# A change to a kernel

A Trainium2 kernel in raw Bass. Each change is traced through the code before it is run; then its result is given, and at the end why.

## The inputs

The reference program's inputs, by name, type and shape:

~~~text
x: float32 [8, 256, 256]
ctx_1024: float32 [8, 256, 256]
fside_Bx1xSxS2_0: float32 [8, 1, 256, 256]
L0_attn_in_proj_w: float32 [256, 1288]
L0_attn_conv_weight: float32 [768, 1, 4]
L0_attn_conv_bias: float32 [768]
L0_attn_dt_bias: float32 [8]
L0_attn_A_log: float32 [8]
L0_attn_D_param: float32 [8]
L0_attn_norm_weight: float32 [512]
L0_attn_out_proj_w: float32 [512, 256]
L0_xattn_Wq: float32 [1024, 256]
L0_xattn_Wk: float32 [1024, 256]
L0_xattn_Wv: float32 [1024, 256]
L0_xattn_Wo: float32 [256, 1024]
L0_ffn_g1: float32 [256]
L0_ffn_g2: float32 [256]
L0_ffn_wq: float32 [256, 256]
L0_ffn_wk: float32 [256, 64]
L0_ffn_wv: float32 [256, 64]
L0_ffn_wo: float32 [256, 256]
L0_ffn_gate: float32 [256, 4]
L0_ffn_w1: float32 [4, 256, 768]
L0_ffn_w2: float32 [4, 768, 256]
L0_ffn_w3: float32 [4, 256, 768]
~~~

## The kernel

This version passes the check below. Parts that the changes do not touch are left out, as marked.

~~~python
from contextlib import ExitStack
import numpy as np
import concourse.bass as bass
from concourse import mybir
F32 = mybir.dt.float32
I32 = mybir.dt.int32
FR = mybir.dt.float32r
ALU = mybir.AluOpType
ACT = mybir.ActivationFunctionType
AX_X = mybir.AxisListType.X
P = 128
B, S, D = 8, 256, 256
# ... lines 13 to 16 left out
GN = GT * P
QT = S // P
DI, NST, NH, HD, TAPS = 512, 128, 8, 64, 4
# ... lines 20 to 26 left out
AH, AKV, AD = 16, 4, 16
REP = AH // AKV
AQKV = (AH + 2 * AKV) * AD
RMS_EPS = 1.1920928955078125e-07
NE, HID = 4, 3 * D
# ... lines 32 to 38 left out
NT = TOK // P
# ... lines 40 to 55 left out
def rope_tables():
    inv = (1.0 / np.float32(10000.0) ** (np.arange(0, AD, 2, dtype=np.float32) / np.float32(AD))).astype(np.float32)
# ... lines 58 to 79 left out
    def link(self, ins):
        self.then(ins)
        self.sync()
# ... lines 83 to 98 left out
    ch.link(dve.scalar_tensor_tensor(out=out, in0=q, scalar=-FIRST_TERM, in1=scaled, op0=ALU.add, op1=ALU.mult))
# ... lines 100 to 102 left out
    ch.link(dve.scalar_tensor_tensor(out=q, in0=q, scalar=1.0 / 0.375 ** 2, in1=t, op0=ALU.mult, op1=ALU.mult))
    ch.link(dve.scalar_tensor_tensor(out=p, in0=q, scalar=-10.0 / 3, in1=q, op0=ALU.add, op1=ALU.mult))
    ch.link(dve.scalar_tensor_tensor(out=out, in0=p, scalar=5.0, in1=out, op0=ALU.add, op1=ALU.mult))
# ... lines 106 to 128 left out
def part_high(act, out, psum, scale=None):
    if scale is None:
        return act.activation(out, psum, ACT.Copy)
    return act.activation(out, psum, ACT.Identity, scale=scale)
def part_low(dve, out, psum, high, scale=None):
    return dve.scalar_tensor_tensor(out=out, in0=psum, scalar=1.0 if scale is None else scale,
                                    in1=high.bitcast(F32), op0=ALU.mult, op1=ALU.subtract)
# ... lines 136 to 142 left out
def load_weights(nc, ctx, I, W, RAWS, K, XN, ps, stored):
# ... lines 144 to 149 left out
    with ExitStack() as own:
        st, mv, rstd, nt = (own.enter_context(nc.sbuf_tensor(f"w_{n}", shape, F32)) for n, shape in
# ... lines 152 to 214 left out
        ins = split_matmul(pe, bank[:], [x[:, k, t * P:(t + 1) * P] for x in context],
                           [w[:, k, half * 512:(half + 1) * 512] for w in W["wv"]], k == 0, k == KD - 1)
# ... lines 217 to 227 left out
        ins = split_matmul(pe, bank[0:NH, :], [w[:, k, PROJ - NH:PROJ] for w in W["win"]],
                           (K["uh"][:, k, :], K["ul"][:, k, :]), k == 0, k == KD - 1)
# ... lines 230 to 233 left out
        ins = split_matmul(pe, bank[:], [w[:, k, w0:w0 + P] for w in W["win"]],
                           (K["uh"][:, k, :], K["ul"][:, k, :]), k == 0, k == KD - 1)
# ... lines 236 to 238 left out
        ins = split_matmul(pe, bank[:], (K["uh"][:, k, t * P:(t + 1) * P], K["ul"][:, k, t * P:(t + 1) * P]),
                           [w[:, k, 0:DI] for w in W["win"]], k == 0, k == KD - 1)
    return ins
def stage_mamba(nc, ctx, g, I, W, RAWS, K, XN, XG, CX, ps, s, w, last):
    with ExitStack() as own:
        def sb(name, shape, dt=F32):
            return own.enter_context(nc.sbuf_tensor(f"a_{name}{g}", shape, dt))
# ... lines 246 to 268 left out
        upto, after = K["const"][:, C_UPTO:C_UPTO + P], K["const"][:, C_AFTER:C_AFTER + P]
        AHEAD = 2 if g else 0
# ... lines 271 to 429 left out
        def _(act):
# ... lines 431 to 440 left out
            for n in range(CT + 1):
                if n < CT:
# ... lines 443 to 447 left out
                    act.activation(cv[:, n % 3, :], J[n % 2][:], ACT.Identity, bias=K["tapb"][:, f:f + 1],
                                   scale=K["taps"][:, f, TAPS - 1:TAPS]).then_inc(s["conv_begun"], 1)
                if g and n == CT:
                    act.wait_ge(s["logits_ready"], 1)
                    act.activation(K["logits"][:, (g - 1) * GT:g * GT, :], T[1][:, 0:GT * NE].rearrange("p (t e) -> p t e", e=NE),
                                   ACT.Copy).then_inc(s["logits_copied"], 1)
# ... lines 454 to 456 left out
                if n >= 1:
                    act.wait_ge(s["conv_done"], n)
                    act.activation(xs[:, ORDER[n - 1], :], cv[:, (n - 1) % 3, :], ACT.Silu, scale=2.0).then_inc(s["conv_silu"], 1)
                if 2 <= n < GT + 2:
                    t = n - 2
                    if t >= AHEAD:
                        act.wait_ge(s["z_projected"], t + 1 - AHEAD)
                    act.activation(zg[:, t, :], ZB[t][:], ACT.Silu).then_inc(s["z_gated"], 1)
            def high(t):
                act.wait_ge(s["y_turned"], t + 1)
                part_high(act, yh[:, t].rearrange("p k n -> p (k n)"), T[t % 2][:]).then_inc(s["y_high"], 1)
            def squares(t):
# ... lines 469 to 471 left out
                act.activation(sq, y[:, t % 2, :], ACT.Square, accum_out=ss[:, t:t + 1]).then_inc(s["y_squares"], 1)
            def split_high(i):
                n, k = SPLIT[i]
                act.wait_ge(*((w["wout_scaled"], 1) if n == "wout" else (w[f"{n}_in"], 16)))
                act.activation(piece_of(W[n][0], n, k, SIZE[n]), piece_of(RAWS[n], n, k, SIZE[n]),
                               ACT.Copy).then_inc(w["mamba_high"], 1)
# ... lines 478 to 496 left out
            act.activation(context_high[:], CX[0][:].rearrange("p k n -> p (k n)"), ACT.Copy).then_inc(s["context_high"], 1)
# ... lines 498 to 500 left out
        def _(dve):
# ... lines 502 to 516 left out
            def split_low(i):
                n, k = SPLIT[i]
                dve.wait_ge(w["mamba_high"], i + 1)
                dve.tensor_tensor(piece_of(W[n][1], n, k, SIZE[n]), piece_of(RAWS[n], n, k, SIZE[n]),
                                  piece_of(W[n][0], n, k, SIZE[n]).bitcast(F32), ALU.subtract).then_inc(w["mamba_low"], 1)
# ... lines 522 to 531 left out
            dve.reciprocal(den[:], den[:]).then_inc(s["den_inverted"], 1)
            for n in range(2, CT):
                convolve(n)
            def heads(ap):
# ... lines 536 to 538 left out
            def front(t):
# ... lines 540 to 549 left out
                dve.tensor_tensor(heads(xd[:, t % 2, :]), heads(T[t % 2][:]), wide(dt[:, t, :]), ALU.mult).then_inc(s["x_times_dt"], 1)
# ... lines 551 to 561 left out
            def mid(t):
                dve.wait_ge(s["z_gated"], t + 1)
                dve.wait_ge(s["y_product"], t + 1)
                if t >= 2:
                    dve.wait_ge(s["y_turned"], t - 1)
                    dve.wait_ge(s["y_squares"], t - 1)
                if t % QT:
                    dve.wait_ge(s["state_product"], t // QT + 1)
                    dve.wait_ge(s["chunk_decays_exp"], t + 1)
                    dve.tensor_tensor(heads(yo), heads(YO[:]), wide(dec[:, t, :]), ALU.mult).then_inc(s["state_part"], 1)
# ... lines 572 to 576 left out
            def low(t):
                dve.wait_ge(s["y_high"], t + 1)
                part_low(dve, yl[:, t].rearrange("p k n -> p (k n)"), T[t % 2][:],
                         yh[:, t].rearrange("p k n -> p (k n)")).then_inc(s["y_low"], 1)
            for i in range(GT + 1):
                if i < GT:
                    if i == 0:
# ... lines 584 to 588 left out
                        dve.wait_ge(last["stored"], 32)
# ... lines 590 to 602 left out
            for t in range(GT):
                dve.wait_ge(s["out_projected"], t + 1)
# ... lines 605 to 614 left out
def stage_cross(nc, ctx, g, W, RAWS, K, XN, XG, CX, KL, ps, s, w, last):
    with ExitStack() as own:
        def sb(name, shape, dt=F32):
            return own.enter_context(nc.sbuf_tensor(f"b_{name}{g}", shape, dt))
# ... lines 619 to 629 left out
        AHEAD, PB = 3, 4
        pp = sb("pp", [P, PB, QT, S])
        nm, sums, rc = sb("nm", [P, PB, QT]), sb("sums", [P, PB, QT]), sb("rc", [P, PB, QT])
        pt = sb("pt", [P, 2, 2 * S])
# ... lines 634 to 636 left out
        NU = ET * 2
        NHD = 2 * NU
# ... lines 639 to 643 left out
        def heads(part, j):
# ... lines 645 to 686 left out
        def _(pool):
            def normalise(n):
                pool.wait_ge(s["sums_inverted"], n + 1)
                pool.tensor_tensor(pp[:, n % PB], pp[:, n % PB], rc[:, n % PB].unsqueeze(2).to_broadcast([P, QT, S]),
                                   ALU.mult).then_inc(s["probs_normalised"], 1)
            for n in range(NHD):
                normalise(n)
                if n % 4 == 3 and n // 4 < len(SPLIT):
# ... lines 695 to 697 left out
                    pool.tensor_tensor(piece_of(W[name][1], name, k, SIZE[name]), piece_of(RAWS[name], name, k, SIZE[name]),
                                       piece_of(W[name][0], name, k, SIZE[name]).bitcast(F32),
                                       ALU.subtract).then_inc(w["cross_low"], 1)
        @block.tensor
        def _(pe):
# ... lines 703 to 716 left out
            def scores(n):
# ... lines 718 to 723 left out
                if n >= 2:
                    pe.wait_ge(s["scores_masked"], 2 * (n - 1))
# ... lines 726 to 732 left out
            def turn(n):
                pe.wait_ge(s["probs_normalised"], n + 1)
# ... lines 735 to 743 left out
            def values(u):
# ... lines 745 to 747 left out
                if u >= 2:
                    pe.wait_ge(s["heads_low"], u - 1)
# ... lines 750 to 753 left out
                ins.then_inc(s["values_ready"], 1)
            def project_out(b, k):
                pe.wait_ge(s["heads_low"], 2 * k + b + 1)
# ... lines 757 to 763 left out
                if k == ET - 1:
                    ins.then_inc(s["out_projected"], 1)
# ... lines 766 to 804 left out
        def _(act):
            def place_v(n):
# ... lines 807 to 809 left out
                act.activation(va[:, t, half * 8:half * 8 + 8, :], bank[:].rearrange("p (h d) -> p h d", h=8),
                               ACT.Copy).then_inc(s["v_placed_by_scalar"], 1)
            def place(j, which):
# ... lines 813 to 819 left out
                else:
# ... lines 821 to 823 left out
                    act.activation(kh[:], bank_of(j, which)[:], ACT.Copy).then_inc(s["k_high"], 1)
            def high(u):
                j, b = u // 2, u % 2
                act.wait_ge(s["values_ready"], u + 1)
                if j >= ET // 2:
                    act.wait_ge(s["qk_projected"], projected(ET - 1, 1 if j < ET // 2 + KD else 0))
                act.activation(heads(0, j)[:, b * S:(b + 1) * S], O2[u % 2][:, 0:S], ACT.Copy).then_inc(s["heads_high"], 1)
            def place_probs(n):
                act.wait_ge(s["probs_turned"], n + 1)
                if n >= 2:
                    act.wait_ge(s["values_ready"], n // 2)
                act.activation(pt[:, 0, :], T2[0][:], ACT.Copy).then_inc(s["probs_placed_by_scalar"], 1)
            place_v(0)
            act.wait_ge(s["x_turned"], 1)
            for k in range(KD):
                part_high(act, uh[:, k, :], T2[k][:]).then_inc(s["x_high"], 1)
# ... lines 840 to 848 left out
            for n in range(2 * NU + 4):
                if n < NHD:
                    for qt in range(QT):
                        act.wait_ge(s["scores_masked"], 2 * n + qt + 1)
                        act.activation(pp[:, n % PB, qt, :], pp[:, n % PB, qt, :], ACT.Exp, bias=nm[:, n % PB, qt:qt + 1],
                                       scale=-1.0, accum_out=sums[:, n % PB, qt:qt + 1]).then_inc(s["probs_exp"], 1)
# ... lines 855 to 862 left out
                if n % 4 == 3 and n // 4 < len(SPLIT):
                    i = n // 4
                    name, k = SPLIT[i]
                    act.wait_ge(w[f"{name}_in"], 32 * REP if name == "awo" else 16)
                    act.activation(piece_of(W[name][0], name, k, SIZE[name]), piece_of(RAWS[name], name, k, SIZE[name]),
                                   ACT.Copy).then_inc(w["cross_high"], 1)
        @block.vector
        def _(dve):
# ... lines 871 to 876 left out
            def masked(n):
                b = n // 2 % 2
                dve.wait_ge(s["scores_ready"], n + 1)
                if n >= PB:
                    dve.wait_ge(s["probs_turned"], n - PB + 1)
                for qt in range(QT):
                    dve.tensor_tensor_reduce(out=pp[:, n % PB, qt, :], in0=S2[n % 2][:, qt * S:(qt + 1) * S],
                                             in1=mask[:, b * QT + qt, :], scale=-1.0, scalar=3e38, op0=ALU.add,
                                             op1=ALU.min, accum_out=nm[:, n % PB, qt:qt + 1]).then_inc(s["scores_masked"], 1)
            def invert(n):
                dve.wait_ge(s["probs_exp"], 2 * (n + 1))
                dve.reciprocal(rc[:, n % PB], sums[:, n % PB]).then_inc(s["sums_inverted"], 1)
            def place(n):
                dve.wait_ge(s["probs_turned"], n + 1)
                if n >= 2:
                    dve.wait_ge(s["values_ready"], n // 2)
                dve.tensor_copy(pt[:, 1, :], T2[1][:]).then_inc(s["probs_placed_by_vector"], 1)
            def low(u):
                j, b = u // 2, u % 2
                dve.wait_ge(s["heads_high"], u + 1)
                part_low(dve, heads(1, j)[:, b * S:(b + 1) * S], O2[u % 2][:, 0:S],
                         heads(0, j)[:, b * S:(b + 1) * S]).then_inc(s["heads_low"], 1)
            def place_low(j, which):
# ... lines 900 to 906 left out
                else:
# ... lines 908 to 910 left out
                    part_low(dve, kl[:], bank_of(j, which)[:], kh[:]).then_inc(s["k_low"], 1)
            for k in range(KD):
                dve.wait_ge(s["x_high"], k + 1)
                part_low(dve, ul[:, k, :], T2[k][:], uh[:, k, :]).then_inc(s["x_low"], 1)
# ... lines 915 to 933 left out
            def add(t):
                dve.wait_ge(s["out_projected"], t // QT + 1)
# ... lines 936 to 941 left out
def stage_attention(nc, ctx, g, I, W, K, XN, XG, RAW, rows_of, ps, s, weights_in, last):
    weights, at_rows, at_out = rows_of
    with ExitStack() as own:
        def sb(name, shape, dt=F32):
            return own.enter_context(nc.sbuf_tensor(f"c_{name}{g}", shape, dt))
        if g < NG - 1:
            qv, kv = sb("qv", [P, 2, 2, GN], FR), sb("kv", [P, 2, 2, GN], FR)
        parts = sb("parts", [P, 2 * KD * GN], FR)
        xr = sb("xr", [P, GT, D])
        oh, ol = (x.rearrange("p (k n) -> p k n", k=KD) for x in (parts[:, 0:KD * GN], parts[:, KD * GN:2 * KD * GN]))
# ... lines 952 to 954 left out
        rstd, scale = roots[:, 0], roots[:, 1]
# ... lines 956 to 959 left out
        NR, HALF = AH + AKV, AD // 2
        rot = sb("rot", [P, 2, NR * AD])
        ks = sb("ks", [P, GT, AKV, 2, AD], FR)
        v = sb("v", [P, GT, AKV, 2 * AD])
        if g == NG - 1:
            qv, kv = sb("qv", [P, 2, 2, GN], FR), sb("kv", [P, 2, 2, GN], FR)
        heads = sb("heads", [P, KD, 2, GN], FR)
        qs = heads[:].rearrange("p k b n -> p (k b n)"), parts[:]
# ... lines 968 to 976 stand in the diff
        ident, identr = K["const"][:, C_ID:C_ID + P], K["identr"][:]
        causal = K["const"][:, C_CAUSAL:C_CAUSAL + QT * P]
        BB, SB, TB, OB = ps[0], ps[1:4], ps[4:6], ps[6:8]
        RB = (*SB, OB[0])
        NHD = 2 * AH
        PER = 2 * REP
        NEXT = (NHD - 10, NHD - 6)
        block = own.enter_context(nc.Block())
# ... lines 985 to 990 stand in the diff
            return rot[:, t % 2, x * AH * AD // 2:(x + 1) * AH * AD // 2].rearrange("p (a h d) -> p a h d", a=REP, h=2).unsqueeze(
                2).to_broadcast([P, REP, 2, 2, AD])
        def doubled(x, t):
            at = t * 2 * REP * P
            return qs[x][:, at // 2:at // 2 + REP * P].rearrange("p (a b h c d) -> p a b h c d", a=REP, b=2, h=2, c=2)
        def pair(t, m, a):
            at = (t * REP + m % 2 * 2 + a) * P
            return qs[m // 2][:, at:at + P]
        def rows(a):
            return K["const"][:, C_ROW + a:C_ROW + a + 1]
        def half(t, hf):
# ... lines 1002 to 1011 stand in the diff
            mine = [i for i in range(n + 1) if by_scalar(i) == by_scalar(n)]
            return s["probs_placed_by_scalar" if by_scalar(n) else "probs_placed_by_vector"], len(mine)
        def where(n):
            return n // PER, n % PER // REP, n % REP
        @block.sync
        def _(sp):
            sp.dma_start(XN[:], I["x"][(g + 1) % NG]).then_inc(s["next_x_in"], 16)
            clear(sp, last)
# ... lines 1020 to 1025 left out
                    sp.dma_start(w2[:, e], weights["w2"][e]).then_inc(weights_in, 16)
            sp.wait_ge(s["residual_added"], GT)
            sp.dma_start(at_out[g], XG[:]).then_inc(s["stored"], 16)
            sp.wait_ge(s["h_normed"], GT)
            sp.dma_start(at_rows[g], xr[:]).then_inc(s["stored"], 16)
# ... lines 1031 to 1036 stand in the diff
                pool.wait_ge(s["qk_high"], 3 * t + 1)
                k = rot[:, t % 2, AH * AD:NR * AD].rearrange("p (g d) -> p g d", g=AKV)
                pool.tensor_tensor(ks[:, t, :, 1, :], k, ks[:, t, :, 0, :].bitcast(F32), ALU.subtract).then_inc(s["qk_low"], 1)
                for x in range(2):
# ... lines 1041 to 1050 stand in the diff
            transposes_in(pe, xr, ident, TB, KD, s["y_normed"], s["y_turned"])
            keep_busy(pe, OB[1], K, 10)
            pe.wait_ge(s["y_low"], KD)
            for t in range(GT):
                for k in range(KD):
                    ins = split_matmul(pe, ps[t][:, 0:AQKV], (uh[:, k, t * P:(t + 1) * P], ul[:, k, t * P:(t + 1) * P]),
                                       [w[:, k, :] for w in W["aqkv"]], k == 0, k == KD - 1)
                ins.then_inc(s["qkv_projected"], 1)
            def turn_first(hf):
# ... lines 1060 to 1063 left out
                ins.then_inc(s["k_turned"], 1)
# ... lines 1065 to 1068 left out
            def repeat_first(hf):
                pe.wait_ge(s["k_copied"], hf + 1)
# ... lines 1071 to 1074 left out
            def build(i):
# ... lines 1076 to 1080 left out
                if what == 2:
                    pe.matmul(BB[:], repeated[:, m], kT[:], start=True, stop=True).then_inc(s["built_ready"], 1)
# ... lines 1083 to 1085 left out
                ins.then_inc(s["built_ready"], 1)
            def scores(n):
# ... lines 1088 to 1095 left out
                else:
                    pe.wait_ge(s["scores_masked"], 2 * (n - 2))
                for qt in range(QT):
                    at, w = (b * QT + qt) * P, (qt + 1) * P
                    ins = pe.matmul(SB[n % 3][:, qt * P:qt * P + w], qv[:, m % 2, r // 2, at:at + P],
# ... lines 1101 to 1107 stand in the diff
                    ins = pe.transpose(TB[n % 2][:, i * P:(i + 1) * P], pp[:, n % PB, i * P:(i + 1) * P], ident)
                ins.then_inc(s["probs_turned"], 1)
            def values(u):
# ... lines 1111 to 1125 stand in the diff
                    for t in range(QT):
                        ins = pe.transpose(bank[:, (k * QT + t) * P:(k * QT + t + 1) * P],
                                           src[:, hf * QT + t, k * P:(k + 1) * P], ident)
                ins.then_inc(done, 1)
            pe.wait_ge(s["repeat_set"], 1)
            keep_busy(pe, OB[1], K, 8)
# ... lines 1132 to 1138 left out
            for n in range(1, AHEAD):
                scores(n)
            for n in range(NHD + 1):
                if n + AHEAD < NHD:
                    scores(n + AHEAD)
                if n < NHD:
# ... lines 1145 to 1147 left out
                if n >= 4 and (n - 4) % REP == 0:
                    values((n - 4) // REP)
                if n in NEXT:
                    k = NEXT.index(n)
                    if k == 0:
                        pe.wait_ge(s["built_placed"], 3 * AKV - 3)
                        pe.wait_ge(s["next_normed"], GT)
                    else:
                        pe.wait_ge(s["next_low"], k)
                    for t in range(GT):
# ... lines 1158 to 1164 stand in the diff
                ins.then_inc(s["out_projected"], 1)
            pe.wait_ge(s["scores_masked"], 2 * NHD)
            project(0)
            project(1)
            if g < NG - 1:
                pe.wait_ge(s["next_low"], KD)
# ... lines 1171 to 1173 left out
            if g < NG - 1:
                project_dt(pe, OB[1], K, W)
            pe.wait_ge(s["h_normed"], QT)
# ... lines 1177 to 1180 left out
            else:
                keep_busy(pe, OB[1], K, 12)
            pe.wait_ge(s["h_normed"], GT)
            turn_half(1, xr, TB[0], s["h_turned"])
            if g < NG - 1:
                project_gate(pe, OB[0], 1, K, W).then_inc(s["next_projected"], 1)
                pe.wait_ge(s["next_projected"], 1)
        @block.scalar
        def _(act):
            for k in range(KD):
                act.wait_ge(s["y_turned"], k + 1)
                part_high(act, uh[:, k, :], TB[k][:], K["g1"][:, k:k + 1]).then_inc(s["y_high"], 1)
            def split(t):
                act.wait_ge(s["qk_rotated"], t + 1)
                k = rot[:, t % 2, AH * AD:NR * AD].rearrange("p (g d) -> p g d", g=AKV)
                act.activation(ks[:, t, :, 0, :], k, ACT.Copy).then_inc(s["qk_high"], 1)
                for x in range(2):
                    act.activation(doubled(x, t)[:, :, :, :, 0, :], rotated(x, t), ACT.Copy).then_inc(s["qk_high"], 1)
            def copy_k(hf):
                act.wait_ge(s["k_turned"], hf + 1)
                act.activation(kT[:, cols(hf)], KB[hf][:, 0:QT * P], ACT.Copy).then_inc(s["k_copied"], 1)
            def place_first_q(hf):
                act.wait_ge(s["first_q_built"], hf + 1)
                act.activation(qv[:, 0, :, cols(hf)], QB[hf][:].rearrange("p (a n) -> p a n", a=2), ACT.Copy).then_inc(s["first_q_placed"], 1)
            def place_first_kv(hf):
                act.wait_ge(s["first_kv_built"], hf + 1)
                for a in range(2):
                    ins = act.activation(kv[:, 0, a, cols(hf)], VB[hf][:, 0:QT * P], ACT.Copy, scale=rows(a))
                ins.then_inc(s["first_kv_placed"], 1)
            def built(i):
                m, what = i // 3 + 1, i % 3
                act.wait_ge(s["built_ready"], i + 1)
                if m >= 2:
                    act.wait_ge(s["scores_ready"], PER * (m - 1))
                if what == 2:
                    for a in range(2):
                        ins = act.activation(kv[:, m % 2, a, :], BB[:], ACT.Copy, scale=rows(a))
                else:
                    ins = act.activation(qv[:, m % 2, what, :], BB[:], ACT.Copy)
                ins.then_inc(s["built_placed"], 1)
            def place(n):
                act.wait_ge(s["probs_turned"], n + 1)
# ... lines 1223 to 1232 stand in the diff
            copy_k(0)
            place_first_q(0)
            place_first_kv(0)
            split(3)
            copy_k(1)
            place_first_q(1)
            place_first_kv(1)
            for n in range(NHD + AHEAD + 1):
# ... lines 1241 to 1250 stand in the diff
                    built(3 * ((n - AHEAD) // PER) + (n - AHEAD) % PER // 2)
                if n - AHEAD - 1 in NEXT:
# ... lines 1253 to 1261 stand in the diff
                    act.wait_ge(s["h_squares"], t)
                act.activation(sq[:], ln[:, t, :], ACT.Square, accum_out=ss[:, t:t + 1]).then_inc(s["h_squares"], 1)
            for t in range(GT):
                squares(t)
            act.wait_ge(s["out_projected"], GT)
            for hf in range(2):
                act.wait_ge(s["h_turned"], hf + 1)
                for k in range(KD):
                    part_high(act, half(oh, hf)[:, k, :], turned(TB[1 - hf])[:, k, :], K["g2"][:, k:k + 1]).then_inc(s["h_high"], 1)
        @block.vector
        def _(dve):
# ... lines 1273 to 1278 left out
            for t in range(GT):
                dve.tensor_scalar(xr[:, t, :], XG[:, t, :], mv[:, t, 0:1], scale[:, t:t + 1],
                                  ALU.subtract, ALU.mult).then_inc(s["y_normed"], 1)
            for t in range(GT):
                dve.tensor_scalar(ln[:, t, :], XG[:, t, :], mv[:, t, 0:1], rstd[:, t:t + 1],
                                  ALU.subtract, ALU.mult).then_inc(s["layer_norm_ready"], 1)
            for k in range(KD):
                dve.wait_ge(s["y_high"], k + 1)
                part_low(dve, ul[:, k, :], TB[k][:], uh[:, k, :], K["g1"][:, k:k + 1]).then_inc(s["y_low"], 1)
            def halves(ap):
                return ap.rearrange("p (h c d) -> p h c d", c=2, d=HALF)
            def table(t, i):
                return K["rope"][:, t % QT, i, :].unsqueeze(1).to_broadcast([P, NR, HALF])
            for t in range(GT):
                dve.wait_ge(s["qkv_projected"], t + 1)
                src, a, b = halves(ps[t][:, 0:NR * AD]), halves(ra[:, t % 2]), halves(rb[:, t % 2])
                if t >= 2:
                    dve.wait_ge(s["qk_rotated"], t - 1)
                ch.then(dve.tensor_tensor(a, src, K["rope"][:, t % QT, 0, :].unsqueeze(1).unsqueeze(1)
                                          .to_broadcast([P, NR, 2, HALF]), ALU.mult))
# ... lines 1299 to 1305 left out
                dve.tensor_copy(v[:, t].rearrange("p (a e) d -> p a (e d)", e=2).rearrange("p a (f d) -> p a f d", d=AD)[:, :, 0:4:3, :],
                                ps[t][:, NR * AD:AQKV].rearrange("p (a e d) -> p a e d", e=2, d=AD)).then_inc(s["v_copied"], 1)
            def masked(n):
                dve.wait_ge(s["scores_ready"], n + 1)
                if n >= PB:
                    dve.wait_ge(s["probs_turned"], n - PB + 1)
                for qt in range(QT):
                    w = slice(qt * P, qt * P + (qt + 1) * P)
# ... lines 1314 to 1332 stand in the diff
                        dve.wait_ge(s["next_x_in"], 16)
                    moments(dve, ch, XN[:, step, :], st[:, step, :], mvn[:, step, :])
                elif step == GT:
                    ch.sync()
# ... lines 1337 to 1342 left out
                else:
                    for t in range((step - GT - 3) * 2, (step - GT - 2) * 2):
                        dve.tensor_scalar(xr[:, t, :], XN[:, t, :], mvn[:, t, 0:1], rstn[:, t:t + 1],
                                          ALU.subtract, ALU.mult).then_inc(s["next_normed"], 1)
# ... lines 1347 to 1354 stand in the diff
                    k = NEXT.index(n - AHEAD - 2)
                    dve.wait_ge(s["next_high"], k + 1)
# ... lines 1357 to 1365 stand in the diff
                dve.tensor_tensor(ln[:, t, :], ln[:, t, :], RB[t][:, 0:D], ALU.add).then_inc(s["h_ready"], 1)
            def add_x(t):
                dve.wait_ge(s["h_ready"], t + 1)
                dve.tensor_tensor(XG[:, t, :], XG[:, t, :], ln[:, t, :], ALU.add).then_inc(s["residual_added"], 1)
            def norm(hf):
                dve.wait_ge(s["h_squares"], QT * (hf + 1))
                two = slice(hf * QT, (hf + 1) * QT)
                inverse_root(dve, ch, rs[:, two], ss[:, two], D * RMS_EPS, (nt[:, 0, two], nt[:, 1, two], nt[:, 2, two]))
                for t in range(hf * QT, (hf + 1) * QT):
                    dve.tensor_scalar(xr[:, t, :], ln[:, t, :], rs[:, t:t + 1], float(D) ** 0.5,
                                      ALU.mult, ALU.mult).then_inc(s["h_normed"], 1)
            def low(hf):
                dve.wait_ge(s["h_high"], (hf + 1) * KD)
                for k in range(KD):
                    part_low(dve, half(ol, hf)[:, k, :], turned(TB[1 - hf])[:, k, :], half(oh, hf)[:, k, :],
# ... lines 1381 to 1394 left out
def stage_experts(nc, ctx, I, K, W, RAW, normed_rows, out, at_stage, ps, s, stored):
    with ExitStack() as own:
        def sb(name, shape, dt=F32):
            return own.enter_context(nc.sbuf_tensor("e_" + name, shape, dt))
# ... lines 1399 to 1427 left out
        upto, after = K["const"][:, C_UPTO:C_UPTO + P], K["const"][:, C_AFTER:C_AFTER + P]
        low_of = K["const"][:, C_LOW:C_LOW + NE * NE].rearrange("p (e j) -> p e j", e=NE)
        LG, SUMS, LIST = ps[7], ps[6], ps[5]
        UA, UB, UC, HT0, HT1, XB, DN = ps[0], ps[1], ps[2], ps[3], ps[4], ps[5], ps[6:8]
        END = HID - MID
        gathered = [s[f"gathered_{i}"] for i in range(3)]
# ... lines 1434 to 1437 left out
        def lows(e, part):
            last = 3 * e + (1, 2)[part]
# ... lines 1440 to 1452 left out
        def _(pool):
            def low_piece(j):
                i = BY_POOL[j]
                pool.wait_ge(s["weights_high"], i + 1)
                pool.tensor_tensor(piece(wl, i), piece(RAW, i), piece(wh, i).bitcast(F32),
                                   ALU.subtract).then_inc(s["weights_low_by_pool"], 1)
            def gather(n):
                if n >= 3:
                    pool.wait_ge(s["x_turned"], n - 2)
                pool.indirect_dma_start(xg[:, n % 3, :], None, normed_rows,
                                        bass.IndirectOffsetOnAxis(ap=ids[:, n:n + 1], axis=0)).then_inc(gathered[n % 3], 16)
# ... lines 1464 to 1479 left out
        def _(pe):
# ... lines 1481 to 1492 left out
            def turn_x(n):
                pe.wait_ge(gathered[n % 3], 16 * (n // 3 + 1))
# ... lines 1495 to 1556 left out
        def _(act):
            act.wait_ge(s["logits_ready"], 1)
            act.activation(lg[:, NT - GT:NT, :], LG[:, 0:GT * NE].rearrange("p (t e) -> p t e", e=NE),
                           ACT.Copy).then_inc(s["logits_copied"], 1)
# ... lines 1561 to 1564 left out
            for i in range(len(PIECES)):
                act.activation(piece(wh, i), piece(RAW, i), ACT.Copy).then_inc(s["weights_high"], 1)
                if i == 5:
                    act.wait_ge(s["chosen"], 2)
                    act.activation(ch_[:], comb[:], ACT.Copy).then_inc(s["weights_rounded"], 1)
            def x_high(n):
                act.wait_ge(s["x_turned"], n + 1)
                for k in range(KD):
                    part_high(act, xh[:, n % 2, k], XB[:, k * P:(k + 1) * P], K["g2"][:, k:k + 1]).then_inc(s["x_high"], 1)
            x_high(0)
            for n in range(SLOTS + 1):
                if n < SLOTS:
                    act.wait_ge(s["up_first"], n + 1)
                    act.activation(th[:, n % 2, 0:MID], UA[:], ACT.Tanh, scale=0.5).then_inc(s["first_tanh"], 1)
                if n:
# ... lines 1580 to 1582 left out
                    act.activation(hh[:, (n - 1) % 2, 0:4].rearrange("p a b -> p (a b)"), HT0[:], ACT.Copy).then_inc(s["hidden_high"], 1)
                    act.wait_ge(s["hidden_turned"], 2 * n)
                    act.activation(hh[:, (n - 1) % 2, 4:HT].rearrange("p a b -> p (a b)"), HT1[:, 0:END],
                                   ACT.Copy).then_inc(s["hidden_high"], 1)
                if n < SLOTS:
                    act.wait_ge(s["up_last"], n + 1)
                    act.activation(th[:, n % 2, MID:HID], UB[:, 0:END], ACT.Tanh, scale=0.5).then_inc(s["last_tanh"], 1)
# ... lines 1590 to 1592 left out
        def _(dve):
            ch = Chain(dve, s["chain"])
            def low_piece(j):
                i = BY_VECTOR[j]
                dve.wait_ge(s["weights_high"], i + 1)
                dve.tensor_tensor(piece(wl, i), piece(RAW, i), piece(wh, i).bitcast(F32),
                                  ALU.subtract).then_inc(s["weights_low_by_vector"], 1)
# ... lines 1600 to 1604 left out
            dve.tensor_tensor(ex[:], lg[:], mx[:].unsqueeze(2).to_broadcast([P, NT, NE]), ALU.subtract).then_inc(s["logits_shifted"], 1)
# ... lines 1606 to 1625 left out
            sums = SUMS[:, 0:2 * NT * NE].rearrange("p (c t e) -> p c t e", c=2, e=NE)
# ... lines 1627 to 1703 left out
            for n in range(SLOTS + 1):
                if n < SLOTS:
                    silu(n, UA[:], slice(0, MID), s["first_tanh"], s["first_silu"])
                if n:
                    hidden_low(n - 1)
                if n < SLOTS:
                    silu(n, UB[:, 0:END], slice(MID, HID), s["last_tanh"], s["last_silu"])
                    gated(n, UB[:, END:MID], slice(MID, HID), s["last_silu"], s["last_ready"])
                if n + 1 < SLOTS:
                    x_low(n + 1)
                if n < SLOTS:
                    dve.wait_ge(s["up_mid"], n + 1)
                    gated(n, UC[:], slice(0, MID), s["first_silu"], s["first_ready"])
# ... lines 1717 to 1721 left out
SEM_A = ("early_masked context_high context_low v_projected next_ctx next_mask x_times_dt decay_rates decay_sums decays_masked dt_projected dt_copied dt_turned "
         "conv_done conv_projected z_projected conv_silu x_turned small_bank_read chunk_scores "
         "decays_exp z_gated decay_sums_half scores_decayed y_product x_decayed state_part "
         "state_product y_gated y_low y_turned residual_added out_projected conv_begun minus_abs_dt "
         "exp_dt y_high y_squares chunk_decays_exp logits_ready logits_copied den_inverted rates_chain chain")
SEM_B = ("probs_placed_by_scalar probs_placed_by_vector q_moved_even q_moved_odd k_moved_even k_moved_odd "
         "k_low_moved_even k_low_moved_odd q_low k_high v_placed_by_scalar v_placed_by_vector v_projected k_low qk_projected "
         "scores_masked scores_ready probs_exp sums_inverted probs_normalised probs_turned values_ready heads_low "
# ... lines 1730 to 1738 stand in the diff
         "gathered_0 gathered_1 gathered_2 x_turned x_high x_low up_first up_last up_mid first_tanh last_tanh "
         "first_silu last_silu last_ready first_ready hidden_turned hidden_high hidden_low down_ready rows_scaled scattered")
def decoder_layer(nc, I, out):
    with ExitStack() as ctx:
        def sb(name, shape, dt=F32):
            return ctx.enter_context(nc.sbuf_tensor(name, shape, dt))
        ps = [ctx.enter_context(nc.psum_tensor(f"bank{i}", [P, 512], F32)) for i in range(8)]
# ... lines 1746 to 1756 left out
            def sb(name, shape, dt=F32):
                return attn.enter_context(nc.sbuf_tensor(name, shape, dt))
# ... lines 1759 to 1832 left out
~~~

## The check

Each version is built for the chip and then run in the instruction-level simulator with its race detector on. The run must end, and the outputs must be finite and agree with the reference within bounds. A version can fail by a data race, a semaphore race, a deadlock, NaN or inf, wrong values, a read of memory that it has not written, or a refusal by the build. The simulator fills memory that was never written with NaN and refuses most reads of bytes that still belong to an earlier tile.

## Change 1, to the kernel above

~~~diff
--- before.py
+++ after.py
@@ -968,9 +968,11 @@
         kT = sb("kT", [P, GN], FR)
         repeat = sb("repeat", [P, 2 * AKV, 4, AD], FR)
         repeated = repeat[:].rearrange("p (m a) b d -> p m (a b d)", a=2)
-        AHEAD, PB, VB_, NB = 3, 5, 2 * REP, 3
+        AHEAD, PB, VB_, NB = 3, 4, 2 * REP, 3
         pp = sb("pp", [P, PB, NB * P])
-        nm, sums, rc = sb("nm", [P, PB, QT]), sb("sums", [P, PB, QT]), sb("rc", [P, PB, NB])
+        nm = sb("nm", [P, PB, QT])
+        ones = sb("ones", [P, 2, 2, AD])
+        inv, prod = sb("inv", [P, S]), sb("prod", [P, 2, S])
         pt = sb("pt", [P, VB_, NB * P])
         spare = pt[:].rearrange("p a b -> p (a b)")
         ra, rb = (spare[:, i * 2 * NR * AD:(i + 1) * 2 * NR * AD].rearrange("p (a b) -> p a b", a=2) for i in range(2))
@@ -985,6 +987,7 @@
         FIRST = 2
         KB, QB, VB = TB, (OB[0], BB), (OB[1], OB[1])
         NORM = 8
+        EVENTS = 3 * REP, 4 * REP, 7 * REP
         def cols(hf):
             return slice(hf * QT * P, (hf + 1) * QT * P)
         def rotated(x, t):
@@ -1002,10 +1005,6 @@
             return t[:, :, hf * 2 * P:(hf + 1) * 2 * P]
         def turned(bank):
             return bank[:].rearrange("p (k n) -> p k n", k=KD)
-        def evacuated(i):
-            return (i + 1) // 2, slice((0, 0, S)[i], (GN, S, GN)[i])
-        def gathered(u):
-            return OB[u >= 4 and u % 2 == 0]
         def by_scalar(n):
             return n % 3 == 0
         def placed(n):
@@ -1031,6 +1030,9 @@
         @block.gpsimd
         def _(pool):
             pool.memset(v[:], 0.0).then_inc(s["values_cleared"], 1)
+            for x in range(2):
+                pool.memset(ones[:, x, x], 1.0)
+                pool.memset(ones[:, x, 1 - x], 0.0)
             pool.tensor_copy(repeat[:], identr.bitcast(F32).rearrange("p (a d) -> p a d", d=AD).unsqueeze(2)
                              .to_broadcast([P, 2 * AKV, 4, AD])).then_inc(s["repeat_set"], 1)
             for t in range(GT):
@@ -1041,10 +1043,10 @@
                     pool.wait_ge(s["qk_high"], 3 * t + 2 + x)
                     pool.tensor_tensor(doubled(x, t)[:, :, :, :, 1, :], rotated(x, t), doubled(x, t)[:, :, :, :, 0, :].bitcast(F32),
                                        ALU.subtract).then_inc(s["qk_low"], 1)
-            for n in range(NHD):
-                pool.wait_ge(s["sums_inverted"], n + 1)
-                pool.tensor_tensor(pp[:, n % PB].rearrange("p (i k) -> p i k", i=NB), pp[:, n % PB].rearrange("p (i k) -> p i k", i=NB),
-                                   rc[:, n % PB].unsqueeze(2).to_broadcast([P, NB, P]), ALU.mult).then_inc(s["probs_normalised"], 1)
+            for e in range(4):
+                pool.wait_ge(s["heads_high"], e + 1)
+                pool.tensor_tensor(heads[:, e // 2, 1, e % 2 * S:(e % 2 + 1) * S], prod[:, e % 2],
+                                   heads[:, e // 2, 0, e % 2 * S:(e % 2 + 1) * S].bitcast(F32), ALU.subtract).then_inc(s["heads_low"], 1)
         @block.tensor
         def _(pe):
             keep_busy(pe, OB[1], K, 16)
@@ -1101,7 +1103,7 @@
                                     kv[:, m % 2, r % 2, b * S:b * S + w], start=True, stop=True)
                 ins.then_inc(s["scores_ready"], 1)
             def turn(n):
-                pe.wait_ge(s["probs_normalised"], n + 1)
+                pe.wait_ge(s["probs_exp"], 2 * (n + 1))
                 if n >= 2:
                     pe.wait_ge(*placed(n - 2))
                 for i in range(NB):
@@ -1111,15 +1113,19 @@
                 m, b, _ = where(REP * u)
                 for r in range(REP):
                     pe.wait_ge(*placed(REP * u + r))
-                if u == 5:
-                    pe.wait_ge(s["heads_low"], 1)
-                out = [gathered(u)[r * 2 * AD:(r + 1) * 2 * AD, b * S:(b + 1) * S] for r in range(REP)]
-                first, last = u in (0, 4, 5), u in (3, 6, 7)
+                if u in (4, 5):
+                    pe.wait_ge(s["heads_scaled"], u - 3)
+                out = [OB[b][r * 2 * AD:(r + 1) * 2 * AD] for r in range(REP)]
+                one = ones[:, m % 2].rearrange("p a d -> p (a d)")
+                first, last = m % 2 == 0, m % 2 == 1
                 for r in range(REP):
-                    pe.matmul(out[r], v[:, b * QT, m, :], pt[:, (REP * u + r) % VB_, 0:2 * P], start=first, stop=False)
+                    pe.matmul(out[r][:, 0:S], v[:, b * QT, m, :], pt[:, (REP * u + r) % VB_, 0:2 * P], start=first, stop=False)
                 for r in range(REP):
-                    ins = pe.matmul(out[r][:, P:2 * P], v[:, b * QT + 1, m, :], pt[:, (REP * u + r) % VB_, 2 * P:NB * P],
-                                    start=False, stop=last)
+                    pe.matmul(out[r][:, S:2 * S], one, pt[:, (REP * u + r) % VB_, 0:2 * P], start=False, stop=False)
+                for r in range(REP):
+                    pe.matmul(out[r][:, P:S], v[:, b * QT + 1, m, :], pt[:, (REP * u + r) % VB_, 2 * P:NB * P], start=False, stop=False)
+                for r in range(REP):
+                    ins = pe.matmul(out[r][:, S + P:2 * S], one, pt[:, (REP * u + r) % VB_, 2 * P:NB * P], start=False, stop=last)
                 ins.then_inc(s["values_ready"], 1)
             def turn_half(hf, src, bank, done):
                 for k in range(KD):
@@ -1158,7 +1164,7 @@
                         ins = pe.transpose(BB[:, t * P:(t + 1) * P], xr[:, t, k * P:(k + 1) * P], ident)
                     ins.then_inc(s["next_turned"], 1)
             def project(t):
-                pe.wait_ge(s["heads_low"], 2 + t // QT)
+                pe.wait_ge(s["heads_low"], 3 + t // QT)
                 for k in range(KD):
                     ins = split_matmul(pe, RB[t][:, 0:D], [heads[:, k, part, t * P:(t + 1) * P] for part in range(2)],
                                        [w[:, k, :] for w in W["awo"]], k == 0, k == KD - 1)
@@ -1223,10 +1229,9 @@
                 if n >= VB_:
                     act.wait_ge(s["values_ready"], n // REP - 1)
                 act.activation(pt[:, n % VB_, :], TB[n % 2][:, 0:NB * P], ACT.Copy).then_inc(s["probs_placed_by_scalar"], 1)
-            def heads_high(i):
-                act.wait_ge(s["values_ready"], (4, 7, 8)[i])
-                j, at = evacuated(i)
-                part_high(act, heads[:, j, 0, at], OB[i % 2][:, at]).then_inc(s["heads_high"], 1)
+            def heads_high(e):
+                act.wait_ge(s["heads_scaled"], e + 1)
+                act.activation(heads[:, e // 2, 0, e % 2 * S:(e % 2 + 1) * S], prod[:, e % 2], ACT.Copy).then_inc(s["heads_high"], 1)
             split(0)
             split(1)
             split(2)
@@ -1241,10 +1246,10 @@
                 if n < NHD:
                     act.wait_ge(s["scores_masked"], 2 * n + 1)
                     act.activation(pp[:, n % PB, 0:P], pp[:, n % PB, 0:P], ACT.Exp, bias=nm[:, n % PB, 0:1],
-                                   scale=-1.0, accum_out=sums[:, n % PB, 0:1]).then_inc(s["probs_exp"], 1)
+                                   scale=-1.0).then_inc(s["probs_exp"], 1)
                     act.wait_ge(s["scores_masked"], 2 * n + 2)
                     act.activation(pp[:, n % PB, P:NB * P], pp[:, n % PB, P:NB * P], ACT.Exp, bias=nm[:, n % PB, 1:2],
-                                   scale=-1.0, accum_out=sums[:, n % PB, 1:2]).then_inc(s["probs_exp"], 1)
+                                   scale=-1.0).then_inc(s["probs_exp"], 1)
                 if n >= AHEAD and n - AHEAD < NHD and by_scalar(n - AHEAD):
                     place(n - AHEAD)
                 if n >= AHEAD and (n - AHEAD) % PER in (0, 2, 4) and (n - AHEAD) // PER + 1 < AKV:
@@ -1253,9 +1258,9 @@
                     k = NEXT.index(n - AHEAD - 1)
                     act.wait_ge(s["next_turned"], k + 1)
                     part_high(act, uh[:, k, :], BB[:]).then_inc(s["next_high"], 1)
-                if n - AHEAD - 1 in (4 * REP, 7 * REP):
-                    heads_high((n - AHEAD) // (7 * REP))
-            heads_high(2)
+                if n - AHEAD - 2 in EVENTS:
+                    heads_high(EVENTS.index(n - AHEAD - 2))
+            heads_high(3)
             def squares(t):
                 act.wait_ge(s["h_ready"], t + 1)
                 if t:
@@ -1314,19 +1319,17 @@
                     dve.tensor_tensor_reduce(out=pp[:, n % PB, w], in0=SB[n % 3][:, w], in1=causal[:, (QT - 1 - qt) * P:QT * P],
                                              scale=-AD ** -0.5, scalar=3e38, op0=ALU.add, op1=ALU.min,
                                              accum_out=nm[:, n % PB, qt:qt + 1]).then_inc(s["scores_masked"], 1)
-            def invert(n):
-                dve.wait_ge(s["probs_exp"], 2 * (n + 1))
-                dve.reciprocal(rc[:, n % PB, 0:QT], sums[:, n % PB])
-                dve.reciprocal(rc[:, n % PB, QT:NB], sums[:, n % PB, QT - 1:QT]).then_inc(s["sums_inverted"], 1)
             def place(n):
                 dve.wait_ge(s["probs_turned"], n + 1)
                 if n >= VB_:
                     dve.wait_ge(s["values_ready"], n // REP - 1)
                 dve.tensor_copy(pt[:, n % VB_, :], TB[n % 2][:, 0:NB * P]).then_inc(s["probs_placed_by_vector"], 1)
-            def heads_low(i):
-                dve.wait_ge(s["heads_high"], i + 1)
-                j, at = evacuated(i)
-                part_low(dve, heads[:, j, 1, at], OB[i % 2][:, at], heads[:, j, 0, at]).then_inc(s["heads_low"], 1)
+            def scale_heads(e):
+                dve.wait_ge(s["values_ready"], (3, 4, 7, 8)[e])
+                if e >= 2:
+                    dve.wait_ge(s["heads_low"], e - 1)
+                ch.link(dve.reciprocal(inv[:], OB[e % 2][:, S:2 * S]))
+                dve.tensor_tensor(prod[:, e % 2], OB[e % 2][:, 0:S], inv[:], ALU.mult).then_inc(s["heads_scaled"], 1)
             def next_norm(step):
                 if step < GT:
                     if step == 0:
@@ -1347,8 +1350,6 @@
             for n in range(NHD + AHEAD + 1):
                 if n < NHD:
                     masked(n)
-                if 1 <= n <= NHD:
-                    invert(n - 1)
                 if NORM <= n < NORM + GT + 5:
                     next_norm(n - NORM)
                 if n - AHEAD - 2 in NEXT:
@@ -1357,9 +1358,9 @@
                     part_low(dve, ul[:, k, :], BB[:], uh[:, k, :]).then_inc(s["next_low"], 1)
                 if n >= AHEAD and n - AHEAD < NHD and not by_scalar(n - AHEAD):
                     place(n - AHEAD)
-                if n - AHEAD - 2 in (4 * REP, 7 * REP):
-                    heads_low((n - AHEAD) // (7 * REP))
-            heads_low(2)
+                if n - AHEAD - 1 in EVENTS:
+                    scale_heads(EVENTS.index(n - AHEAD - 1))
+            scale_heads(3)
             def add(t):
                 dve.wait_ge(s["out_projected"], t + 1)
                 dve.wait_ge(s["layer_norm_ready"], t + 1)
@@ -1730,9 +1731,9 @@
          "x_turned x_low out_projected q_high heads_high "
          "x_high chain residual_added")
 SEM_C = ("next_projected first_q_built first_q_placed first_kv_built first_kv_placed v_copied next_x_in residual_added stored h_low values_cleared repeat_set qk_high qk_low built_placed scores_ready "
-         "sums_inverted probs_normalised y_normed y_turned y_low qkv_projected built_ready scores_masked "
+         "y_normed y_turned y_low qkv_projected built_ready scores_masked "
          "probs_exp probs_placed_by_scalar probs_placed_by_vector probs_turned values_ready "
-         "k_turned k_copied next_normed next_low next_turned heads_low out_projected h_normed "
+         "k_turned k_copied next_normed next_low next_turned heads_scaled heads_low out_projected h_normed "
          "h_turned y_high qk_rotated next_high heads_high h_ready h_squares h_high chain layer_norm_ready")
 SEM_E = ("tables_in logits_ready logits_copied logits_shifted gate_exp chain chosen counted weights_rounded "
          "positions_ready lists_ready slots_ready weights_high weights_low_by_pool weights_low_by_vector "
~~~

### Trace

1. Diff order.
- Buffers: PB 5→4 (`pp`, `nm`); `sums` and `rc` go; `ones`, `inv`, `prod` come.
- `EVENTS` = (12, 16, 28) is added; `evacuated` and `gathered` go.
- Pool: four memsets of `ones`; the normalising loop becomes four `heads_low` subtractions.
- PE: `turn` waits on `probs_exp`; `values` uses `OB[b]` and adds row-sum matmuls; `project` waits `heads_low` 3 or 4.
- ACT: `heads_high` reads `prod`; Exp loses `accum_out`.
- DVE: `invert` and `heads_low` go; `scale_heads` comes.
- Semaphores: `heads_scaled` in, `sums_inverted` and `probs_normalised` out.

2. Space. The new buffers cost 256 + 1024 + 2048 = 3328 B per partition. One `pp` slot (1536), `sums` (40), `rc` (60) and 8 B of `nm` leave. Net growth is 1684 B before padding. The total cannot be formed because many allocations are left out.

3. Who writes `ones` before PE reads it? The memsets carry no increment, but the following `tensor_copy(repeat[:]...)` increments `repeat_set`, and PE has `pe.wait_ge(s["repeat_set"], 1)` before its loop. The Trainium skill's GPSIMD page says each core starts N+1 after its own share of N, and an instruction completes only when all eight cores are done. Completion of the copy therefore covers the memsets. All four [P, 16] blocks are written.

4. Shapes and sums. `where(4u)` gives m = u//2, b = u%2. `one` is [128, 32], with ones in half m%2, the same layout as the 32-wide `v` row. Rows r*32 + 16*(m%2) of columns 256:512 receive that head's sum over keys. Key block 0 covers queries 0:256 (`0:2P`); block 1 covers queries 128:256 (`2P:3P` into `S+P:2S`). Both columns 0:S and S:2S get the same two contributions. Every exponent of a query and head uses the same `nm`, so division after the value matmul gives the softmax.

5. Written bits. At u=0 each r starts at `OB[0]` quadrant r, columns 0:256, with `start=True`. The skill's PSUM page says this clears the whole bank in that quadrant. The `one` matmul with `start=False` then overwrites columns 256:512, and the P-wide ones add. u=2 (m=1) has no start and adds. u=1 starts `OB[1]`, u=3 adds; u=4 and u=5 start again. The start for r touches no other quadrant, so no partial sum is lost.

6. Is `OB[1]` free at u=1, when it formerly entered at u=4? Its last other reader is ACT `place_first_kv(1)`, issued before the ACT loop. `values(0)` waits on scalar placements from that loop, so the read is complete. `keep_busy` on it is PE's own work.

7. PSUM reuse. `scale_heads(0)` reads `OB[0]` after `values_ready` 3 (u=0,1,2); PE may then run u=3 into `OB[1]`, another bank. u=4 waits `heads_scaled` 1; u=5 waits 2. `scale_heads(2)` waits 7 while u=7 writes `OB[1]`; `scale_heads(3)` waits 8. `project(3)` writes `RB[3]` = `OB[0]` after `heads_low` 4. Could something write `OB[1]` between `project(1)` and `heads_low` 4? Lines 1171 to 1173 are left out; the printed `project_dt(pe, OB[1], K, W)` follows them, so nothing printed shows a write there.

8. `pp` ring at PB=4. `masked(n)` waits `probs_turned` n-3, so `turn(n-4)` has finished reading the slot; that turn waited `probs_exp` 2(n-3), so ACT has read `nm` too. Does the shorter ring deadlock? `turn(n-4)` needs `placed(n-6)`, from iteration n-3 of DVE or ACT, before `masked(n)`. A values call at PE n-5 needs `placed(n-6)` as well. n=27: `masked(27)` needs `turn(23)`; PE iteration 26 waits `next_low` 1, produced at DVE 27 after `masked(27)`. No cycle. `built_placed` 9, whose last increment comes at ACT 23, needs `masked(23)`, hence `turn(19)`, before PE 21.

9. Events. DVE runs `scale_heads` at n=16, 20, 32 and after the loop. ACT runs `heads_high` at n=17, 21, 33 and after. At 16, `values(2)` is at PE 12 with placements up to 11 (iteration 14). At 20, `values(3)` at PE 16 needs placement 15 at ACT 18. At 32, `values(6)` at PE 28 needs placement 27 at ACT 30. The final one needs `values(7)` at PE 32 with placement 31 at DVE 34 and placement 30 at ACT 33, issued ahead of `heads_high(2)`. `values(4)` at PE 20 waits on DVE 16. The chain closes without a loop.

10. `inv` and `prod`. `ch.link(dve.reciprocal(...))` waits before the multiply reads `inv`. Can `scale_heads(1)` overwrite `inv` while the first multiply reads? `masked(20)` waits for `scores(20)`, which waited `scores_masked` 36, that is `masked(17)`, queued after that multiply on a strict FIFO. For e=3, `values_ready` 8 needs DVE `place(31)`, later than multiply 2; for e=2, further masked rounds cover it. `prod` slot 0 is rewritten at e=2 after `heads_low` 1, which follows both the ACT and Pool reads; slot 1 after `heads_low` 2.

11. `heads` aliases `qs[0]`. Writing now begins at ACT 17 after `values_ready` 3 rather than 4. `pair` reads `qs[m // 2]`, so `heads` serves only m=0 and 1. The m=1 pieces must be placed for `scores(8)` at PE 5, and `values(2)` at PE 12 is later, so those reads are over. m=2 and 3 read `parts`, which these writes do not touch.

12. Projection. `project(0)` and `project(1)` read b=0 of both k: e=0 and e=2, covered by `heads_low` 3. `project(2)` and `project(3)` need e=1 and 3: 4. Pool is the only incrementer.

13. Waits lost with the removed blocks. `turn` formerly waited through Pool and DVE. Now `probs_exp` follows `scores_masked`, and DVE issues `masked` after the `v` copies and the `ra`/`rb` work inside `pt`; both hazards stay ordered.

14. Operand rules. Pool reads only SBUF (`prod`, `heads`). DVE reads one PSUM input with SBUF `inv`. The matmuls pair F32 with F32, at most 256 columns, in one bank. Sums are near 1 or above, so the reciprocal is finite.

15. Weighing. The riskiest new access is the early use of `OB[1]` and its late read by `scale_heads(3)`, closed by `if u in (4, 5): pe.wait_ge(s["heads_scaled"], u - 3)` and `project`'s `heads_low` wait. The remaining doubts are the unseen lines between the projections and the 1684 B of growth. The forecast is that the check passes.

Verdict before the run: it passes the check (chance of passing: 84 in 100).

### Result

The version passed the check.

## Why change 1 passed

A near version deadlocked:

~~~text
DeadlockException: Deadlock detected!
simulate(): machine quiescent with 42 timeline(s) still parked — deadlock:
  core 0 I-2674: parked on SemWait { wait: SyncWait { sync_type: semaphore, id: 107, ant_name: Some("c_residual_added"), wait_mode: sem_ge_imm, wait_value: Some(4), wait_reg: None }, receive_overhead_ns: 0 }
  core 0 I-2714: parked on SemWait { wait: SyncWait { sync_type: semaphore, id: 140, ant_name: Some("c_heads_high"), wait_mode: sem_ge_imm, wait_value: Some(3), wait_reg: None }, receive_overhead_ns: 35 }
[cut]
~~~

From that version to this one:

~~~diff
--- before.py
+++ after.py
@@ -1114,5 +1114,5 @@
                 for r in range(REP):
                     pe.wait_ge(*placed(REP * u + r))
-                if u >= 4:
+                if u in (4, 5):
                     pe.wait_ge(s["heads_scaled"], u - 3)
                 out = [OB[b][r * 2 * AD:(r + 1) * 2 * AD] for r in range(REP)]
~~~

The tightest place is the two-way exchange between `values` and `scale_heads`. `OB[b]` is used for one pair m=0,1 and again for m=2,3. The start matmuls at u=4 and u=5 must follow the reads by `scale_heads(0)` and `scale_heads(1)`. These wait for `values_ready` 3 and 4, so the PE's waits for `heads_scaled` 1 and 2 order the reuse and can be met.

At u=6 and u=7, `first` is false: the matmuls add to banks that must not be scaled yet. `scale_heads(2)` and `scale_heads(3)` wait for `values_ready` 7 and 8, which u=6 and u=7 themselves produce. `if u in (4, 5):` leaves those two calls without the wait.

The near version has `if u >= 4:`, so u=6 waits for `heads_scaled` 3. That increment needs `scale_heads(2)`, which needs `values_ready` 7, which needs u=6. The rule is a plain cycle of waits and comes from the code. Its message shows I-2714 parked on `c_heads_high` 3, the Pool's wait for e=2, and I-2674 on `c_residual_added` 4, the store's wait. Both lie downstream. The PE and DVE waits are not in the printed part of the message, but the one changed line and the counts in the code force the cycle.

The trace in hindsight. The forecast was right. Steps 7 and 9 decided it: step 7 gives the waits at u=4 and u=5 and the 7 and 8 of the later scalings, and step 9 places the events around them. Neither says that extending the guard to u=6 would close a cycle.



Step 7 rested on left-out lines between the projections, step 11 on partly omitted build lines, and step 10 on a branch of `scores` whose condition is left out. Step 2 left the space total open. The result settles these for the build and simulator: the kernel fits and no race was reported. It settles nothing about the chip.

To carry over. When a consumer's scaling is moved after an accumulation that spans several calls, check that the producer waits for it only at calls that restart the bank, and that no such wait needs an increment which that same call must first enable.
